# A change to a kernel

A Trainium2 kernel in raw Bass. Each change is traced through the code before it is run; then its result is given, and at the end why.

## The inputs

From the reference program:

~~~python
kernel_name = 'mk_adaln_ffn_d1_seqx_r8_2f0212'
~~~

The reference program's inputs, by name, type and shape:

~~~text
x: float32 [128, 32, 512]
itok_B_78_3631: int32 [128]
L0_cond_log_dt: float32 [32]
L0_cond_C: float32 [32, 64, 2]
L0_cond_log_A_real: float32 [32, 64]
L0_cond_A_imag: float32 [32, 64]
L0_cond_D: float32 [32]
L0_ffn_gate_w: float32 [1376, 512]
L0_ffn_up_w: float32 [1376, 512]
L0_ffn_down_w: float32 [512, 1376]
L0_ffn_gate_w_scale: float32 []
L0_ffn_up_w_scale: float32 []
L0_ffn_down_w_scale: float32 []
L0_ffn_gate_in_scale: float32 []
L0_ffn_up_in_scale: float32 []
L0_ffn_down_in_scale: float32 []
~~~

## The kernel

This version passes the check below. Parts that the changes do not touch are left out, as marked.

~~~python
from contextlib import ExitStack
import math
import numpy as np
import concourse.bass as bass
from concourse import mybir
F32 = mybir.dt.float32
F32R = mybir.dt.float32r
BF16 = mybir.dt.bfloat16
I32 = mybir.dt.int32
U16 = mybir.dt.uint16
ALU = mybir.AluOpType
ACT = mybir.ActivationFunctionType
P = 128
B, C, L = 128, 32, 512
N = 64
I = 1376
HB = 4
NBLK = C // HB
TOK = HB * B
LB = L // P
CH = -(-I // P)
TAIL = I - (CH - 1) * P
PAIRS = (CH + 1) // 2
KA, KB = 16, 32
ANGLE, DECAY, SIN, SIN_HALF = 13, 14, 3, 7
M = KB + KA
JC = C // 2
FIRST = 2
LATE = JC - FIRST
LEN0, UNIT, STEPS = M + 1, M + 1 + 4, M + 1 + 4 + KA
CONSTS = STEPS + M
PADK = P - 1
ROW = 640
K_GROUPS = [slice(0, FIRST), slice(FIRST, 6), slice(6, JC)]
WARM = (1, 1, 8, 2)
EARLY, MIDDLE = 2 * P, 5 * P
READ = 1
EMPTY = 2
UP20 = 2.0 ** 20
HALF_CODE = 2.0 ** -60
Y_SCALE, H_SCALE = 2.0 ** -80, 2.0 ** -20
CODE = 2.0 ** -120
CODES_PER_HIGH, MIDDLE_OF_HIGH = 2.0 ** -4, 2.0 ** -5
HIGH_PER_CODE = 16.0
LOWEST = float(0x8000 + 16 * 0x7E)
TOP = 448.0
MAGIC = 1.5 * 2.0 ** 23
LOG2E = 1.4426950408889634
LN2_HI = 0.693145751953125
LN2_LO = 0.6931471805599453 - LN2_HI
INV_2PI = 1.0 / (2 * math.pi)
TURN = 6.283185
PI2_1 = 6.28125
PI2_2 = 2 * math.pi - PI2_1
PI_IN = 3.1415925
def width(c):
    return P if c < CH - 1 else TAIL
def pair_rows(e):
    return (P, 2) if e < PAIRS - 1 else (TAIL, 1)
def adaln_ffn_kernel(nc, xT, xn, params, scales, unit, stepped, wg_d, wu_d, wd_d, out):
    kfirst = nc.dram_tensor("kfirst_scratch", (HB, ROW), F32, kind="Internal")
    khigh = nc.dram_tensor("khigh_scratch", (C, ROW), F32, kind="Internal")
    klow = nc.dram_tensor("klow_scratch", (C, ROW), F32, kind="Internal")
    first_d = bass.AP(kfirst, 0, [[1, P], [ROW, HB], [1, L]])
    high_d, low_d = (bass.AP(k, 0, [[HB * ROW, NBLK], [1, P], [ROW, HB], [1, L]]) for k in (khigh, klow))
    with ExitStack() as ctx:
        def sb(name, shape, dt=F32):
            return ctx.enter_context(nc.sbuf_tensor(name, shape, dt))
        def sem(name):
            return ctx.enter_context(nc.semaphore(name))
        def bank(name):
            return ctx.enter_context(nc.psum_tensor(name, [P, 512], F32))
        gate_ps = [bank(f"gate_ps{i}") for i in range(2)]
        up_ps = [bank(f"up_ps{i}") for i in range(2)]
        down_ps = [bank(f"down_ps{i}") for i in range(2)]
        y_ps = [bank(f"y_ps{i}") for i in range(2)]
        wg = sb("wg", [P, LB, I], BF16)
        wu = sb("wu", [P, LB, I], BF16)
        wd = sb("wd", [P, CH, L], BF16)
        prm = sb("prm", [P, 6 * JC + CONSTS])
        sl = sb("sl", [P, 6 + B])
        dsk, cst = prm[:, 5 * JC:6 * JC], prm[:, 6 * JC:]
        scl, leni = sl[:, 0:6], sl[:, 6:].bitcast(I32)
        lenf = sb("lenf", [P, B])
        mask = sb("mask", [P, LB, B])
        fac = sb("fac", [P, 10])
        R_GATE, R_UP, S_GATE, S_UP, S_DOWN, R_DOWN, T_UP, D_GATE, D_UP = range(9)
        sm = sb("sm", [P, 40, JC])
        zrow = sb("zrow", [C, P])
        toep_a = sb("toep_a", [P, HB, L])
        th = [sb(f"th{i}", [P, HB, L], F32R) for i in range(2)]
        tl = [sb(f"tl{i}", [P, HB, L], F32R) for i in range(2)]
        xh = [sb(f"xh{i}", [P, 2, L], F32R) for i in range(2)]
        xl = [sb(f"xl{i}", [P, 2, L], F32R) for i in range(2)]
        xt = [sb(f"xt{i}", [P, HB, L]) for i in range(2)]
        res = [sb(f"res{i}", [P, HB, L]) for i in range(2)]
        yv = [sb(f"yv{i}", [P, 2, L]) for i in range(2)]
        yq = [sb(f"yq{i}", [P, 2, LB, TOK], BF16) for i in range(2)]
        sil = [sb(f"sil{i}", [P, TOK]) for i in range(2)]
        hv = [sb(f"hv{i}", [P, 2, TOK]) for i in range(3)]
        hq = [sb(f"hq{i}", [P, CH, TOK], BF16) for i in range(2)]
        def inside(tile, lo, *shape):
            flat = tile[:].rearrange("p a b -> p (a b)")
            flat = flat if flat.dtype == F32 else flat.bitcast(F32)
            flat = flat[:, lo:lo + math.prod(shape)]
            if len(shape) == 3:
                return flat.rearrange("p (j t m) -> p j t m", t=shape[1], m=shape[2])
            return flat.rearrange("p (j m) -> p j m", m=shape[1])
        turns, whole = inside(res[0], 0, JC, M), inside(res[0], JC * M, JC, M)
        wave = inside(res[1], 0, JC, 2, M)
        dec = inside(hq[0], 0, JC, M)
        unit_tile = inside(hq[0], JC * M, 1, P + FIRST * KB)
        one_by_one = unit_tile[:, :, 0:P]
        dsk_first = unit_tile[:, 0, P:].rearrange("p (j b) -> p j b", b=KB)
        by_step = inside(hq[0], JC * M + P + FIRST * KB, LATE, M)[0:LATE]
        decay_t = inside(hq[0], JC * M + P + FIRST * KB + LATE * M, 1, P)[0:LATE]
        gu, gv = inside(hq[1], 0, JC, 2, KA), inside(hq[1], 2 * JC * KA, JC, 2, KA)
        gk = inside(hq[1], 4 * JC * KA, JC, 2, KA)
        krow = inside(hq[1], 6 * JC * KA, C, KB)[0:KA]
        krow_h, krow_l = (t[0:KA].rearrange("p a b -> p (a b)")[:, 0:C * KB].rearrange("p (c b) -> p c b", b=KB)
                          for t in (th[0], tl[0]))
        halves = [slice(0, N), slice(N, P)]
# ... lines 123 to 125 left out
        xt_in = [sem(f"xt_in{i}") for i in range(2)]
        conv_in = [sem(f"conv_in{i}") for i in range(2)]
        copied = [sem(f"copied{i}") for i in range(2)]
        added = [sem(f"added{i}") for i in range(2)]
        xlast_in = sem("xlast_in")
        chain = sem("chain")
        zeros_set, zeros_in, k_stored = sem("zeros_set"), sem("zeros_in"), [sem(f"k_stored{i}") for i in range(len(K_GROUPS))]
        toep_first = [sem(f"toep_first{m}") for m in range(2 * HB)]
# ... lines 134 to 139 left out
        k_ready, k_copied = sem("k_ready"), sem("k_copied")
        k_first, k_split = sem("k_first"), sem("k_split")
# ... lines 142 to 149 left out
        def at_least(eng, s, v):
            if not (isinstance(v, int) and v <= 0):
                eng.wait_ge(s, v)
        def k_in_bank(i, half):
            js = K_GROUPS[i]
            bank, lo = (down_ps, gate_ps, down_ps)[i][half], (0, 0, 2 * KB)[i]
            return bank[0:KA, lo:lo + (js.stop - js.start) * KB].rearrange("p (j b) -> p j b", b=KB)
        def rows_of_k(i, half, rows=krow):
            return rows[:].rearrange("p (j f) b -> p j f b", f=2)[:, K_GROUPS[i], half]
        def late_half(part):
            return slice(FIRST + part * LATE // 2, FIRST + (part + 1) * LATE // 2)
        def arg_in_bank(part):
            return gate_ps[part][:, 0:LATE // 2 * M].rearrange("p (j m) -> p j m", m=M)
        def high(ap):
            return ap.bitcast(U16).rearrange("p a (b s) -> p a b s", s=2)[:, :, :, 1]
        def yq_of(par, h):
            return yq[par][:, :, :, h * B:(h + 1) * B].rearrange("p v k b -> p (v k) b")
        def hq_of(par, e):
            w, k = pair_rows(e)
            return hq[par][0:w, 2 * e:2 * e + k, :]
        def last_bank(t, cols):
            return gate_ps[0] if cols.start else (down_ps[0], down_ps[1], y_ps[0], y_ps[1])[t]
        block = ctx.enter_context(nc.Block())
        @block.sync
        def _(sp):
            sp.dma_start(prm[:], params).then_inc(params_in, 16)
            sp.dma_start(sl[:], scales).then_inc(scales_in, 16)
            sp.wait_ge(zeros_set, 1)
            sp.dma_start(bass.AP(kfirst, 0, [[ROW, HB], [1, PADK]]), zrow[0:HB, 0:PADK]).then_inc(zeros_in, 16)
            for k in (khigh, klow):
                sp.dma_start(bass.AP(k, 0, [[ROW, C], [1, PADK]]), zrow[:, 0:PADK]).then_inc(zeros_in, 16)
            sp.dma_start(unit_tile[:, 0], unit).then_inc(unit_in, 16)
            sp.dma_start(by_step, stepped).then_inc(unit_in, 16)
            def load_x_t(g, par):
                sp.dma_start(xt[par][:], xT[g]).then_inc(xt_in[par], 16)
            def load_toep(g, par):
                sp.dma_start(th[par][:].bitcast(F32), high_d[g]).then_inc(conv_in[par], 16)
                sp.dma_start(tl[par][:].bitcast(F32), low_d[g]).then_inc(conv_in[par], 16)
            def copy_x(g, par):
                sp.dma_start(out[:, bass.ts(g, HB), :], xn[:, bass.ts(g, HB), :]).then_inc(copied[par], 16)
            load_x_t(0, 0)
            load_x_t(1, 1)
            def store_k(b):
                lo, n = 2 * K_GROUPS[b].start, 2 * (K_GROUPS[b].stop - K_GROUPS[b].start)
                sp.wait_ge(k_copied, 2 * b)
                sp.dma_start(bass.AP(khigh, lo * ROW + PADK, [[KB, KA], [ROW, n], [1, KB]]),
                             krow_h[:, lo:lo + n, :].bitcast(F32)).then_inc(k_stored[b], 16)
                sp.wait_ge(k_split, 2 * b)
                sp.dma_start(bass.AP(klow, lo * ROW + PADK, [[KB, KA], [ROW, n], [1, KB]]),
                             krow_l[:, lo:lo + n, :].bitcast(F32)).then_inc(k_stored[b], 16)
            sp.wait_ge(k_first, 2)
            sp.dma_start(bass.AP(kfirst, PADK, [[KB, KA], [ROW, HB], [1, KB]]), krow[:, 0:HB, :]).then_inc(k_stored[0], 16)
            sp.wait_ge(zeros_in, 48)
            sp.wait_ge(k_stored[0], 16)
            for h in range(HB):
                sp.dma_start(toep_a[:, h], first_d[:, h]).then_inc(toep_first[h], 16)
            store_k(1)
            sp.wait_ge(k_stored[1], 32)
            for h in range(HB):
                sp.dma_start(th[1][:, h].bitcast(F32), high_d[1, :, h]).then_inc(toep_first[HB + h], 16)
                sp.dma_start(tl[1][:, h].bitcast(F32), low_d[1, :, h]).then_inc(toep_first[HB + h], 16)
            store_k(2)
            sp.wait_ge(y_ready, HB)
            load_x_t(2, 0)
            sp.wait_ge(k_stored[2], 32)
            load_toep(2, 0)
            copy_x(0, 0)
            for g in range(NBLK - 2):
                if g + 3 < NBLK:
                    sp.wait_ge(y_ready, HB * (g + 2))
                    load_x_t(g + 3, (g + 3) % 2)
                    load_toep(g + 3, (g + 3) % 2)
                if g:
                    sp.wait_ge(added[(g - 1) % 2], 16 * ((g - 1) // 2 + 1))
                copy_x(g + 1, (g + 1) % 2)
            sp.wait_ge(y_ready, HB * (NBLK - 1))
            sp.dma_start(xt[0][:], xn[:, HB * (NBLK - 1):HB * NBLK, :]).then_inc(xlast_in, 16)
            for t, part, cols in LAST_PARTS:
                sp.wait_ge(last_done, t + part + 1)
                sp.dma_start(out[:, HB * (NBLK - 1) + t, cols], xt[0][:, t, cols]).then_inc(stored, 16)
            sp.wait_ge(stored, 16 * len(LAST_PARTS))
        @block.gpsimd
        def _(pool):
            nc.gpsimd.memset(zrow[:], 0.0).then_inc(zeros_set, 1)
            pool.wait_ge(zeros_in, 48)
            pool.wait_ge(scales_in, 16)
            pool.dma_start(wg[:, :, 0:EARLY], wg_d[:, :, 0:EARLY]).then_inc(gate_in, 16)
            pool.dma_start(wu[:, :, 0:EARLY], wu_d[:, :, 0:EARLY]).then_inc(up_in, 16)
            def s(i, n=1):
                return sm[:, i:i + n, :]
            pool.wait_ge(decay_ready, 1)
            nc.gpsimd.tensor_tensor(s(27), s(9), s(9), ALU.mult).then_inc(gain_chain, 1)
            nc.gpsimd.tensor_tensor(s(31, 2), s(37, 2), s(9).broadcast_to([P, 2, JC]), ALU.mult).then_inc(gain_chain, 1)
            pool.wait_ge(gain_chain, 1)
            nc.gpsimd.tensor_tensor(s(27), s(27), s(28), ALU.add).then_inc(norm_ready, 1)
            pool.wait_ge(gain_chain, 2)
            nc.gpsimd.tensor_tensor(s(33), s(31), s(30), ALU.subtract)
            nc.gpsimd.tensor_tensor(s(34), s(29), s(32), ALU.add).then_inc(gain_ready, 1)
            pool.wait_ge(toep_first[HB - 1], 16)
            pool.dma_start(wg[:, :, EARLY:MIDDLE], wg_d[:, :, EARLY:MIDDLE]).then_inc(middle_in, 16)
            pool.dma_start(wu[:, :, EARLY:MIDDLE], wu_d[:, :, EARLY:MIDDLE]).then_inc(middle_in, 16)
            pool.dma_start(wg[:, :, MIDDLE:], wg_d[:, :, MIDDLE:]).then_inc(weights_in, 16)
            pool.dma_start(wu[:, :, MIDDLE:], wu_d[:, :, MIDDLE:]).then_inc(weights_in, 16)
            pool.wait_ge(toep_first[2 * HB - 1], 32)
            pool.dma_start(wd[:, 0:CH - 1, :],
                           wd_d[0:(CH - 1) * P, :].rearrange("(k p) n -> p k n", p=P)).then_inc(down_in, 16)
            pool.dma_start(wd[0:TAIL, CH - 1, :], wd_d[(CH - 1) * P:I, :]).then_inc(down_in, 16)
            def add_to_x(g, par, half):
                at_least(pool, out_done, EMPTY + HB * (g + 1))
                at_least(pool, copied[par], 16 * (half + 1))
                pool.dma_start(out[:, bass.ts(g, HB), :], res[par][:], accum_op=ALU.add).then_inc(added[par], 16)
            add_to_x(0, 0, 0)
            with pool.Fori(0, (NBLK - 4) // 2) as j:
                add_to_x(2 * j + 1, 1, j)
                add_to_x(2 * j + 2, 0, j + 1)
            add_to_x(NBLK - 3, 1, (NBLK - 3) // 2)
            add_to_x(NBLK - 2, 0, (NBLK - 2) // 2)
            pool.wait_ge(added[0], 16 * (NBLK // 2))
            pool.wait_ge(added[1], 16 * (NBLK // 2 - 1))
        @block.scalar
        def _(act):
            act.wait_ge(zeros_set, 1)
            nc.scalar.activation(sil[0][0:C, 0:1], zrow[:, 0:1], ACT.Exp)
            act.wait_ge(params_in, 16)
            act.wait_ge(decay_ready, 1)
            for j in range(FIRST):
                nc.scalar.activation(dec[:, j], cst[:, 0:M], ACT.Exp, scale=sm[:, DECAY, j:j + 1]).then_inc(dec_ready, 1)
            act.wait_ge(turned_ready, 1)
            nc.scalar.copy(decay_t[:, 0], y_ps[0][0:LATE, 0:P]).then_inc(turned_copied, 1)
            act.wait_ge(angle_ready, 1)
            nc.scalar.activation(sm[:, SIN, :], sm[:, ANGLE, :], ACT.Sin)
            nc.scalar.activation(sm[:, SIN_HALF, :], sm[:, ANGLE, :], ACT.Sin, scale=0.5).then_inc(sines_ready, 1)
            def waves(i):
                js = K_GROUPS[i]
                act.wait_ge(turns_ready, i + 1)
                nc.scalar.activation(whole[:, js], turns[:, js], ACT.Abs).then_inc(abs_turns_ready, 1)
                nc.scalar.activation(wave[:, js, 1], turns[:, js], ACT.Sin, scale=-TURN)
                act.wait_ge(abs_turns_ready, i + 1)
                nc.scalar.activation(wave[:, js, 0], whole[:, js], ACT.Sin, bias=cst[:, M:M + 1],
                                     scale=-TURN).then_inc(wave_ready, 1)
            def copy_k(i):
                for half in range(2):
                    act.wait_ge(k_ready, 2 * i + half + 1)
                    nc.scalar.copy(rows_of_k(i, half, krow_h), k_in_bank(i, half)).then_inc(k_copied, 1)
            waves(0)
            for part in range(2):
                act.wait_ge(dec_arg_ready, part + 1)
                nc.scalar.activation(dec[:, late_half(part)], arg_in_bank(part), ACT.Exp).then_inc(dec_ready, 1)
            act.wait_ge(fac_ready, 1)
            nc.scalar.activation(sil[0][:, 0:1], fac[:, 0:1], ACT.Silu)
            waves(1)
            waves(2)
            copy_k(1)
            def high_x(g, par, half, pair):
                at_least(act, xt_in[par], 16 * (half + 1))
                at_least(act, y_ready, HB * (g - 1) + 2 * pair + 2)
                nc.scalar.copy(xh[pair][:], xt[par][:, 2 * pair:2 * pair + 2]).then_inc(x_high, 1)
            def code_y(g, par, h):
                m = HB * g + h
                at_least(act, yv_done, m + 1)
                at_least(act, up_ready, CH * (g - 1))
                values = high(yv[h % 2][:]).rearrange("p v (k b) -> p (v k) b", k=LB)
                nc.scalar.activation(yq_of(par, h).bitcast(U16), values, ACT.Copy, bias=MIDDLE_OF_HIGH,
                                     scale=CODES_PER_HIGH).then_inc(y_coded, 1)
            def code_h(g, par, e, n):
                w, k = pair_rows(e)
                at_least(act, prod_done, n)
                if e == 0:
                    at_least(act, down_ready, READ + HB * (g - 1))
                nc.scalar.activation(hq_of(par, e).bitcast(U16), high(hv[e % 3][0:w, 0:k]), ACT.Copy,
                                     bias=MIDDLE_OF_HIGH, scale=CODES_PER_HIGH).then_inc(h_coded, 1)
            def down_scaled(g, par, half, t):
                if t == 0:
                    at_least(act, copied[par], 16 * (half + 1))
                at_least(act, down_ready, READ + HB * g + t + 1)
                from_bank = y_ps[t % 2] if isinstance(g, int) and g == NBLK - 2 and t >= 2 else down_ps[t % 2]
                nc.scalar.activation(res[par][:, t, :], from_bank[:], ACT.Copy,
                                     scale=fac[:, S_DOWN:S_DOWN + 1]).then_inc(out_done, 1)
            def slots(g, par, half, first, ahead):
                for c in range(CH):
                    n = CH * g + c
                    b = (par + c) % 2
                    w = width(c)
                    at_least(act, gate_ready, n + 1)
                    at_least(act, prod_done, n - 1)
                    nc.scalar.activation(sil[b][0:w, :], gate_ps[b][0:w, :], ACT.Silu,
                                         scale=fac[0:w, S_GATE:S_GATE + 1]).then_inc(silu_done, 1)
                    if c in OUT_SLOTS[:-1] and not first:
                        down_scaled(g - 1, 1 - par, half - (1 - par), OUT_SLOTS.index(c))
                    if c == 1 and not first:
                        code_h(g - 1, 1 - par, PAIRS - 1, n - 1)
                    if c and c % 2 == 0:
                        code_h(g, par, c // 2 - 1, n)
                    if ahead and c in CODE_PLAN:
                        code_y(g + 1, 1 - par, CODE_PLAN[c])
                    if ahead == 2 and c in HIGH_PLAN:
                        high_x(g + 2, par, half + 1, HIGH_PLAN[c])
                    if c == OUT_SLOTS[-1] and not first:
                        down_scaled(g - 1, 1 - par, half - (1 - par), HB - 1)
            act.wait_ge(scales_ready, 1)
            for h in range(HB):
                code_y(0, 0, h)
                if h < 2:
                    act.wait_ge(xt_in[1], 16)
                    nc.scalar.copy(xh[h][:], xt[1][:, 2 * h:2 * h + 2]).then_inc(x_high, 1)
            copy_k(2)
            slots(0, 0, 0, True, 2)
            act.wait_ge(k_stored[0], 16)
            for j in range((NBLK - 4) // 2):
                slots(2 * j + 1, 1, j, False, 2)
                slots(2 * j + 2, 0, j + 1, False, 2)
            slots(NBLK - 3, 1, NBLK // 2 - 2, False, 2)
            slots(NBLK - 2, 0, NBLK // 2 - 1, False, 1)
            slots(NBLK - 1, 1, NBLK // 2 - 1, False, 0)
            code_h(NBLK - 1, 1, PAIRS - 1, CH * NBLK)
        @block.tensor
        def _(pe):
            pe.wait_ge(params_in, 16)
            def unit_terms(i):
                js = K_GROUPS[i]
                for half in range(2):
                    row = slice(N * half, N * half + 1)
                    unit_row = cst[row, UNIT:UNIT + KA]
                    if i == 0:
                        nc.tensor.matmul(k_in_bank(0, half), unit_row, dsk_first[row], start=True, stop=False)
                    else:
                        nc.tensor.matmul(k_in_bank(i, half)[:, :, 0], unit_row, dsk[row, js],
                                         start=False, stop=True).then_inc(k_ready, 1)
            def k_of(i):
                js = K_GROUPS[i]
                pe.wait_ge(g_ready, i + 1)
                for j in range(js.start, js.stop):
                    for t in range(2):
                        for half, rows in enumerate(halves):
                            last = i == 0 and j == js.stop - 1 and t == 1
                            mm = nc.tensor.matmul(k_in_bank(i, half)[:, j - js.start], gk[rows, j, t],
                                                  wave[rows, j, t, 0:KB], start=(i > 0 and j == js.start and t == 0),
                                                  stop=last)
                            if last:
                                mm.then_inc(k_ready, 1)
                if i:
                    unit_terms(i)
            def warm_small(count):
                for n in range(count):
                    nc.tensor.matmul(y_ps[n % 2][:, 0:6 * JC + CONSTS], prm[:, 0:P], prm[:], start=True, stop=True)
            def warm(count):
                for n in range(count):
                    nc.tensor.matmul(y_ps[n % 2][:], wg[:, 0, 0:P], wg[:, 0:2, 0:EARLY], start=True, stop=True)
            pe.wait_ge(unit_in, 32)
            pe.wait_ge(decay_ready, 1)
            nc.tensor.matmul(y_ps[0][0:LATE, 0:P], sm[:, DECAY, FIRST:], one_by_one[:, 0], start=True,
                             stop=True).then_inc(turned_ready, 1)
            pe.wait_ge(turned_copied, 1)
            for part in range(2):
                js = slice(part * LATE // 2, (part + 1) * LATE // 2)
                nc.tensor.matmul(arg_in_bank(part), decay_t[:, 0], by_step[:, js], start=True,
                                 stop=True).then_inc(dec_arg_ready, 1)
            unit_terms(0)
# ... lines 408 to 414 left out
            def conv_first(h):
                pe.wait_ge(toep_first[h], 16)
                if h == 0:
                    pe.wait_ge(xt_in[0], 16)
                at_least(pe, yv_done, h - 1)
                for d in (0, 1, 3, 2):
                    last = nc.tensor.matmul(y_ps[h % 2][:, d * P:L], toep_a[:, h, d * P:(d + 1) * P],
                                            xt[0][:, h, 0:L - d * P], start=(d == 0), stop=(d == 2))
                last.then_inc(y_ready, 1)
            def conv(g, par, half, h, distances):
                m = HB * g + h
                if distances[0] == 0:
                    if isinstance(m, int) and m < 2 * HB:
                        pe.wait_ge(toep_first[m], 32)
                    elif h == 0:
                        at_least(pe, conv_in[par], 32 * half)
                    at_least(pe, x_split, 2 * (g - 1) + h // 2 + 1)
                    at_least(pe, yv_done, m - 1)
                for d in distances:
                    for n, (taps, xs) in enumerate(((th, xh), (th, xl), (tl, xh))):
                        last = nc.tensor.matmul(y_ps[h % 2][:, d * P:L], taps[par][:, h, d * P:(d + 1) * P],
                                                xs[h // 2][:, h % 2, 0:L - d * P], start=(d == 0 and n == 0),
                                                stop=(d == 2 and n == 2))
                if d == 2:
                    last.then_inc(y_ready, 1)
            def down_part(g, par, c):
                for t, k in DOWN_ORDER[HB * c:HB * (c + 1)]:
                    w = width(k)
                    if t == 0:
                        at_least(pe, hq_ready, PAIRS * g + k // 2 + 1)
                    if k == 0:
                        at_least(pe, out_done, EMPTY + HB * g + t - 1)
                    mm = nc.tensor.matmul(down_ps[t % 2][:], hq[par][0:w, k, t * P:(t + 1) * P],
                                          wd[0:w, k, :], start=(k == 0), stop=(k == CH - 1))
                    if k == CH - 1:
                        mm.then_inc(down_ready, 1)
            def wide_down_part(g, par, c):
                lo = sum(WIDE_COUNTS[:c])
                for t, k in WIDE_ORDER[lo:lo + WIDE_COUNTS[c]]:
                    w = width(k)
                    if t == 0:
# ... lines 456 to 458 left out
                    if k == 0 and t >= 2:
                        pe.wait_ge(yv_done, HB * NBLK)
                    mm = nc.tensor.matmul((y_ps if t >= 2 else down_ps)[t % 2][:], hq[par][0:w, k, t * P:(t + 1) * P],
                                          wd[0:w, k, :], start=(k == 0), stop=(k == CH - 1))
                    if k == CH - 1:
                        mm.then_inc(down_ready, 1)
            def by_channel(h):
                pe.wait_ge(yq_ready, h + 1)
                cols = slice(h * B, (h + 1) * B)
                for c in range(2):
                    for ps, wt, version, ready in ((gate_ps, wg, 0, gate_ready), (up_ps, wu, 1, up_ready)):
                        for k in range(LB):
                            mm = nc.tensor.matmul(ps[c][:, cols], wt[:, k, c * P:(c + 1) * P],
                                                  yq[0][:, version, k, cols], start=(k == 0), stop=(k == LB - 1))
                        if h == HB - 1:
                            mm.then_inc(ready, 1)
            def beside(g, par, half, c, down, ahead):
                for step, h, distances in CONV_PLAN.get(c, ()):
                    if step <= ahead and (down or (step, h) != (1, 1)):
                        conv(g + step, (par + step) % 2, half + (1 if step == 2 else par), h, distances)
                if down and not ahead:
                    wide_down_part(g - 1, 1 - par, c)
                elif down:
                    down_part(g - 1, 1 - par, c)
            def slots(g, par, half, down, ahead):
                for c in range(CH):
                    n = CH * g + c
                    b = (par + c) % 2
                    w = width(c)
                    if not (isinstance(n, int) and n < 2):
                        if c * P == MIDDLE and not down:
                            pe.wait_ge(weights_in, 32)
                        at_least(pe, silu_done, n - 1)
                        at_least(pe, prod_done, n - 1)
                        for lo, hi in (((0, HB - 1), (HB - 1, HB)) if c == 0 else ((0, HB),)):
                            if c == 0 and hi == HB:
                                beside(g, par, half, c, down, ahead)
                            if c == 0:
                                at_least(pe, yq_ready, HB * g + hi)
                            cols = slice(lo * B, hi * B)
                            for ps, wt, version, ready in ((gate_ps, wg, 0, gate_ready), (up_ps, wu, 1, up_ready)):
                                for k in range(LB):
                                    mm = nc.tensor.matmul(ps[b][0:w, cols], wt[:, k, c * P:c * P + w],
                                                          yq[par][:, version, k, cols], start=(k == 0), stop=(k == LB - 1))
                                if hi == HB:
                                    mm.then_inc(ready, 1)
                    if c or not down:
                        beside(g, par, half, c, down, ahead)
            for h in range(HB):
                conv_first(h)
            k_of(2)
            pe.wait_ge(k_split, 2)
            pe.wait_ge(up_in, 16)
            by_channel(0)
            conv(1, 1, 0, 0, [0, 1, 3, 2])
            by_channel(1)
            conv(1, 1, 0, 1, [0, 1, 3, 2])
            by_channel(2)
            by_channel(3)
            pe.wait_ge(middle_in, 32)
            slots(0, 0, 0, False, 2)
            pe.wait_ge(k_split, 2 * (len(K_GROUPS) - 1))
            pe.wait_ge(down_in, 32)
            with pe.Fori(0, (NBLK - 4) // 2) as j:
                slots(2 * j + 1, 1, j, True, 2)
                slots(2 * j + 2, 0, j + 1, True, 2)
            slots(NBLK - 3, 1, (NBLK - 3) // 2, True, 2)
            slots(NBLK - 2, 0, (NBLK - 2) // 2, True, 1)
            slots(NBLK - 1, 1, None, True, 0)
            full = slice(0, L)
            for t, chunks, cols in ((0, range(6), full), (1, range(6), full), (0, range(6, 8), full), (1, range(6, 8), full),
                                    (2, range(6), full), (0, range(8, CH), full), (1, range(8, CH), full),
                                    (2, range(6, CH), full), (3, range(CH), slice(0, 3 * P)),
                                    (3, range(CH), slice(3 * P, L))):
                for k in chunks:
# ... lines 534 to 536 left out
                    if k == 0:
                        pe.wait_ge(out_done, EMPTY + HB * (NBLK - 2) + t + 1)
                    mm = nc.tensor.matmul(last_bank(t, cols)[:, cols], hq[1][0:w, k, t * P:(t + 1) * P],
                                          wd[0:w, k, cols], start=(k == 0), stop=(k == CH - 1))
                    if k == CH - 1:
                        mm.then_inc(down_ready, 1)
        @block.vector
        def _(dve):
            v = nc.vector
            done = [0]
            def did(ins):
                done[0] += 1
                ins.then_inc(chain, 1)
                return done[0]
            def after(tag):
                dve.wait_ge(chain, tag)
            def link(ins):
                after(did(ins))
            def s(i, n=1):
                return sm[:, i:i + n, :]
            def f(i):
                return fac[:, i:i + 1]
            def sc(i):
                return scl[:, i:i + 1]
            v.memset(fac[:], 0.0).then_inc(out_done, EMPTY)
            dve.wait_ge(params_in, 16)
            pr = prm[:, 0:5 * JC].rearrange("p (f h) -> p f h", f=5)
            ai, cc = pr[:, 2:3, :], pr[:, 3:5, :]
# ... lines 565 to 570 left out
            def both(ap):
                return ap.broadcast_to([P, 2, JC])
# ... lines 573 to 587 left out
            e = did(v.tensor_scalar(eq, er, 1.0 / math.factorial(7), None, ALU.mult))
            dve.wait_ge(scales_in, 16)
            v.reciprocal(f(R_GATE), sc(0))
            after(e)
# ... lines 592 to 616 left out
            a = did(v.tensor_scalar(s(17), s(15), float(KB), None, ALU.mult))
            dve.wait_ge(decay_ready, 1)
            b = did(v.tensor_scalar(x, decay, -87.0, None, ALU.max))
            def in_steps(ap):
                return ap.rearrange("p j (t m) -> p j t m", m=KA)
            def tau_by_j(js):
                return r[:, :, js].rearrange("p t (j o) -> p j t o", o=1).broadcast_to([P, js.stop - js.start, 3, KA])
            def steps(js):
                table = cst[:, STEPS:CONSTS].rearrange("p (o t m) -> p o t m", o=1, m=KA)
                return table.broadcast_to([P, js.stop - js.start, 3, KA])
            def decayed(i):
                js = K_GROUPS[i]
                n = js.stop - js.start
                dve.wait_ge(wave_ready, i + 1)
                dve.wait_ge(dec_ready, FIRST if i == 0 else FIRST + 2)
                return did(v.tensor_tensor(wave[:, js], wave[:, js],
                                           dec[:, js].rearrange("p j (t m) -> p j t m", t=1).broadcast_to([P, n, 2, M]),
                                           ALU.mult))
# ... lines 635 to 664 left out
            v.tensor_scalar(two_x.bitcast(I32), kx, 127.0, 2.0 ** 23, ALU.add, ALU.mult)
            dve.wait_ge(norm_ready, 1)
            c = did(v.reciprocal(norm, norm))
            after(b)
# ... lines 669 to 671 left out
            v.tensor_tensor(rt_x, rx, two_x, ALU.mult)
            dve.wait_ge(gain_ready, 1)
            after(c)
            c = did(v.tensor_tensor(h, h, both(norm), ALU.mult))
            after(b)
            b = did(v.scalar_tensor_tensor(qx, qx, 1.0 / math.factorial(2), rx, ALU.add, ALU.mult))
            dve.wait_ge(sines_ready, 1)
            a = did(v.scalar_tensor_tensor(cos1, s(SIN_HALF), -2.0, s(SIN_HALF), ALU.mult, ALU.mult))
            after(b)
# ... lines 681 to 697 left out
            def pair_by_j(ap, js, m):
                n = js.stop - js.start
                return ap[:, :, js].rearrange("p (o t) j -> p j t o", t=1).broadcast_to([P, n, 2, m])
            def g_of(i):
                js = K_GROUPS[i]
                w = damped[i]
                after(a)
                after(w)
                v.tensor_tensor(gu[:, js], wave[:, js, :, KB:], pair_by_j(s(38), js, KA), ALU.mult)
                w = did(v.tensor_tensor(gv[:, js], wave[:, js, :, KB:], pair_by_j(s(39), js, KA), ALU.mult))
                after(w)
                v.tensor_tensor(gk[:, js, 0], gu[:, js, 0], gv[:, js, 1], ALU.add)
                v.tensor_tensor(gk[:, js, 1], gv[:, js, 0], gu[:, js, 1], ALU.subtract).then_inc(g_ready, 1)
            g_of(0)
            js = K_GROUPS[1]
            w = did(v.tensor_tensor(in_steps(turns[:, js]), tau_by_j(js), steps(js), ALU.mult))
            last = did(v.tensor_copy(lenf[:], leni))
            after(w)
            w = did(v.tensor_scalar(whole[:, js], turns[:, js], MAGIC, MAGIC, ALU.add, ALU.subtract))
            for half in range(2):
                dve.wait_ge(k_ready, half + 1)
                v.tensor_copy(rows_of_k(0, half), k_in_bank(0, half)).then_inc(k_first, 1)
            after(w)
            v.tensor_tensor(turns[:, js], turns[:, js], whole[:, js], ALU.subtract).then_inc(turns_ready, 1)
            js = K_GROUPS[2]
            w = did(v.tensor_tensor(in_steps(turns[:, js]), tau_by_j(js), steps(js), ALU.mult))
            after(last)
# ... lines 725 to 728 left out
            after(w)
            v.tensor_tensor(turns[:, js], turns[:, js], whole[:, js], ALU.subtract).then_inc(turns_ready, 1)
            damped.append(decayed(1))
            g_of(1)
            v.tensor_scalar(mask[:, 2, :], lenf[:], cst[:, LEN0 + 2:LEN0 + 3], HALF_CODE, ALU.is_gt, ALU.mult)
            v.tensor_scalar(mask[:, 3, :], lenf[:], cst[:, LEN0 + 3:LEN0 + 4], HALF_CODE, ALU.is_gt, ALU.mult).then_inc(scales_ready, 1)
            damped.append(decayed(2))
            g_of(2)
            dve.wait_ge(scales_ready, 1)
            masked = mask[:].rearrange("p k b -> p (k b)")
            def low_k(i):
                for half in range(2):
                    dve.wait_ge(k_copied, 2 * (i - 1) + half + 1)
                    v.tensor_tensor(rows_of_k(i, half, krow_l), k_in_bank(i, half),
                                    rows_of_k(i, half, krow_h).bitcast(F32), ALU.subtract).then_inc(k_split, 1)
            def low_x(g, pair):
                at_least(dve, x_high, 2 * (g - 1) + pair + 1)
                v.tensor_tensor(xl[pair][:], xt[g % 2][:, 2 * pair:2 * pair + 2], xh[pair][:].bitcast(F32),
                                ALU.subtract).then_inc(x_split, 1)
            def scale_y(g, h):
                m = HB * g + h
                q = h % 2
                at_least(dve, y_ready, m + 1)
                at_least(dve, y_coded, m - 1)
                v.scalar_tensor_tensor(yv[q][:, 0, :], y_ps[q][:], f(D_GATE), masked, ALU.mult, ALU.mult)
                v.scalar_tensor_tensor(yv[q][:, 1, :], y_ps[q][:], f(D_UP), masked, ALU.mult,
                                       ALU.mult).then_inc(yv_done, 1)
            def bound_y(g, par, h):
                at_least(dve, y_coded, HB * g + h + 1)
                codes = yq_of(par, h).bitcast(U16)
                v.tensor_scalar(codes, codes, HIGH_PER_CODE, LOWEST, ALU.mult, ALU.min).then_inc(y_bounded, 1)
            def finish_y(g, par, h):
                at_least(dve, y_bounded, HB * g + h + 1)
                v.tensor_scalar(yq_of(par, h), yq_of(par, h), Y_SCALE / CODE, TOP * Y_SCALE, ALU.mult,
                                ALU.min).then_inc(yq_ready, 1)
            def product(n, m, par, c):
                b, w = (par + c) % 2, width(c)
                at_least(dve, silu_done, n + 1)
                at_least(dve, up_ready, n + 1)
                if c % 2 == 0:
                    at_least(dve, h_coded, m - 2)
                v.scalar_tensor_tensor(hv[c // 2 % 3][0:w, c % 2], sil[b][0:w, :], fac[0:w, S_UP:S_UP + 1],
                                       up_ps[b][0:w, :], ALU.mult, ALU.mult).then_inc(prod_done, 1)
            def bound_h(m, par, e):
                at_least(dve, h_coded, m + 1)
                codes = hq_of(par, e).bitcast(U16)
                v.tensor_scalar(codes, codes, HIGH_PER_CODE, LOWEST, ALU.mult, ALU.min).then_inc(h_bounded, 1)
            def finish_h(m, par, e):
                at_least(dve, h_bounded, m + 1)
                v.tensor_scalar(hq_of(par, e), hq_of(par, e), H_SCALE / CODE, TOP * H_SCALE, ALU.mult,
                                ALU.min).then_inc(hq_ready, 1)
            def residual(t, ps, part, cols):
                if t == 0:
                    dve.wait_ge(xlast_in, 16)
                dve.wait_ge(down_ready, READ + HB * (NBLK - 1) + t + part + 1)
                v.scalar_tensor_tensor(xt[0][:, t, cols], ps[:, cols], f(S_DOWN), xt[0][:, t, cols],
                                       ALU.mult, ALU.add).then_inc(last_done, 1)
            def slots(g, par, ahead, first):
                for c in range(CH):
                    n = CH * g + c
                    m = PAIRS * g + c // 2
                    product(n, m, par, c)
                    if c == 1 and not first:
                        bound_h(PAIRS * g - 1, 1 - par, PAIRS - 1)
                        finish_h(PAIRS * g - 1, 1 - par, PAIRS - 1)
                    if ahead and c in SCALE_PLAN:
                        scale_y(g + 1, SCALE_PLAN[c])
                    if c and c % 2 == 0:
                        bound_h(m - 1, par, c // 2 - 1)
                    if ahead and c in FINISH_PLAN:
                        bound_y(g + 1, 1 - par, FINISH_PLAN[c])
                    if c and c % 2 == 0:
                        finish_h(m - 1, par, c // 2 - 1)
                    if ahead and c in FINISH_PLAN:
                        finish_y(g + 1, 1 - par, FINISH_PLAN[c])
                    if ahead == 2 and c in LOW_PLAN:
                        low_x(g + 2, LOW_PLAN[c])
                    if c == CH - 1 and ahead == 2:
                        scale_y(g + 2, 0)
# ... lines 808 to 823 left out
            low_k(2)
            dve.wait_ge(k_ready, 2 * len(K_GROUPS))
            slots(0, 0, 2, True)
            for g in range(1, NBLK - 2):
# ... lines 828 to 835 left out
CONV_PLAN = {
# ... lines 837 to 840 left out
SCALE_PLAN = {0: 1, 3: 2, 5: 3}
CODE_PLAN = {0: 0, 1: 1, 4: 2, 6: 3}
FINISH_PLAN = {1: 0, 2: 1, 5: 2, 7: 3}
HIGH_PLAN = {4: 0, 8: 1}
LOW_PLAN = {5: 0, 9: 1}
OUT_SLOTS = [5, 7, 9, 10]
DOWN_ORDER = [(t, k) for tiles, chunks in (((0, 1), range(6)), ((0, 1), range(6, CH)), ((2, 3), range(CH)))
              for t in tiles for k in chunks]
WIDE_ORDER = [(t, k) for chunks in (range(6), range(6, CH)) for t in range(HB) for k in chunks]
WIDE_COUNTS = [4, 8, 6, 6, 5, 4, 4, 3, 2, 2, 0]
LAST_PARTS = [(0, 0, slice(0, L)), (1, 0, slice(0, L)), (2, 0, slice(0, L)),
              (HB - 1, 0, slice(0, 3 * P)), (HB - 1, 1, slice(3 * P, L))]
def trig_constants():
    t = np.zeros((P, CONSTS), np.float32)
    t[:, 0:KB] = np.arange(KB)
    t[:, KB:M] = KB * np.arange(KA)
    t[:, M] = math.pi / 2
    t[:, LEN0:UNIT] = np.arange(P)[:, None] + P * np.arange(LB)[None, :]
    t[:, STEPS:] = np.concatenate([np.arange(KB), np.arange(KA)]) / (2 * math.pi)
    t[0, UNIT] = t[N, UNIT] = 1.0
    return t
def kernel(**inputs):
# ... lines 863 to 866 left out
    xt = x.transpose(1, 2, 0).reshape(NBLK, HB, LB, P, B)[:, :, :, ::-1, :]
    xt = xt.transpose(0, 3, 1, 2, 4).reshape(NBLK, P, HB, L)
    def by_channel(z):
        return z.reshape(JC, 2, N).transpose(1, 2, 0).reshape(P, JC)
# ... lines 871 to 882 left out
    def by_k(w):
        return w.T.reshape(LB, P, I).transpose(1, 0, 2)
# ... lines 885 to 890 left out
    args = [nc.dram_tensor(k, z.shape, mybir.dt.from_np(z.dtype), kind="ExternalInput").ap() for k, z in arrays.items()]
    args.append(nc.dram_tensor("out", (B, C, L), F32, kind="ExternalOutput").ap())
# ... lines 893 to 896 left out
~~~

## The check

Each version is built for the chip and then run in the instruction-level simulator with its race detector on. The run must end, and the outputs must be finite and agree with the reference within bounds. A version can fail by a data race, a semaphore race, a deadlock, NaN or inf, wrong values, a read of memory that it has not written, or a refusal by the build. The simulator fills memory that was never written with NaN and refuses most reads of bytes that still belong to an earlier tile.

## Change 1, to the kernel above

~~~diff
--- before.py
+++ after.py
@@ -58,10 +58,10 @@
 def pair_rows(e):
     return (P, 2) if e < PAIRS - 1 else (TAIL, 1)
 def adaln_ffn_kernel(nc, xT, xn, params, scales, unit, stepped, wg_d, wu_d, wd_d, out):
-    kfirst = nc.dram_tensor("kfirst_scratch", (HB, ROW), F32, kind="Internal")
+    kraw = nc.dram_tensor("kraw_scratch", (C, ROW), F32, kind="Internal")
     khigh = nc.dram_tensor("khigh_scratch", (C, ROW), F32, kind="Internal")
     klow = nc.dram_tensor("klow_scratch", (C, ROW), F32, kind="Internal")
-    first_d = bass.AP(kfirst, 0, [[1, P], [ROW, HB], [1, L]])
+    raw_d = bass.AP(kraw, 0, [[HB * ROW, NBLK], [1, P], [ROW, HB], [1, L]])
     high_d, low_d = (bass.AP(k, 0, [[HB * ROW, NBLK], [1, P], [ROW, HB], [1, L]]) for k in (khigh, klow))
     with ExitStack() as ctx:
         def sb(name, shape, dt=F32):
@@ -90,6 +90,7 @@
         toep_a = sb("toep_a", [P, HB, L])
         th = [sb(f"th{i}", [P, HB, L], F32R) for i in range(2)]
         tl = [sb(f"tl{i}", [P, HB, L], F32R) for i in range(2)]
+        t3 = [sb(f"t3{i}", [P, HB, P]) for i in range(2)]
         xh = [sb(f"xh{i}", [P, 2, L], F32R) for i in range(2)]
         xl = [sb(f"xl{i}", [P, 2, L], F32R) for i in range(2)]
         xt = [sb(f"xt{i}", [P, HB, L]) for i in range(2)]
@@ -175,8 +176,7 @@
             sp.dma_start(prm[:], params).then_inc(params_in, 16)
             sp.dma_start(sl[:], scales).then_inc(scales_in, 16)
             sp.wait_ge(zeros_set, 1)
-            sp.dma_start(bass.AP(kfirst, 0, [[ROW, HB], [1, PADK]]), zrow[0:HB, 0:PADK]).then_inc(zeros_in, 16)
-            for k in (khigh, klow):
+            for k in (kraw, khigh, klow):
                 sp.dma_start(bass.AP(k, 0, [[ROW, C], [1, PADK]]), zrow[:, 0:PADK]).then_inc(zeros_in, 16)
             sp.dma_start(unit_tile[:, 0], unit).then_inc(unit_in, 16)
             sp.dma_start(by_step, stepped).then_inc(unit_in, 16)
@@ -185,33 +185,36 @@
             def load_toep(g, par):
                 sp.dma_start(th[par][:].bitcast(F32), high_d[g]).then_inc(conv_in[par], 16)
                 sp.dma_start(tl[par][:].bitcast(F32), low_d[g]).then_inc(conv_in[par], 16)
+                sp.dma_start(t3[par][:], raw_d[g, :, :, 3 * P:L]).then_inc(conv_in[par], 16)
             def copy_x(g, par):
                 sp.dma_start(out[:, bass.ts(g, HB), :], xn[:, bass.ts(g, HB), :]).then_inc(copied[par], 16)
             load_x_t(0, 0)
             load_x_t(1, 1)
             def store_k(b):
                 lo, n = 2 * K_GROUPS[b].start, 2 * (K_GROUPS[b].stop - K_GROUPS[b].start)
-                sp.wait_ge(k_copied, 2 * b)
-                sp.dma_start(bass.AP(khigh, lo * ROW + PADK, [[KB, KA], [ROW, n], [1, KB]]),
-                             krow_h[:, lo:lo + n, :].bitcast(F32)).then_inc(k_stored[b], 16)
+                sp.wait_ge(k_copied, 4 * b)
+                for table, rows in ((khigh, krow_h[:].bitcast(F32)), (kraw, krow)):
+                    sp.dma_start(bass.AP(table, lo * ROW + PADK, [[KB, KA], [ROW, n], [1, KB]]),
+                                 rows[:, lo:lo + n, :]).then_inc(k_stored[b], 16)
                 sp.wait_ge(k_split, 2 * b)
                 sp.dma_start(bass.AP(klow, lo * ROW + PADK, [[KB, KA], [ROW, n], [1, KB]]),
                              krow_l[:, lo:lo + n, :].bitcast(F32)).then_inc(k_stored[b], 16)
             sp.wait_ge(k_first, 2)
-            sp.dma_start(bass.AP(kfirst, PADK, [[KB, KA], [ROW, HB], [1, KB]]), krow[:, 0:HB, :]).then_inc(k_stored[0], 16)
+            sp.dma_start(bass.AP(kraw, PADK, [[KB, KA], [ROW, HB], [1, KB]]), krow[:, 0:HB, :]).then_inc(k_stored[0], 16)
             sp.wait_ge(zeros_in, 48)
             sp.wait_ge(k_stored[0], 16)
             for h in range(HB):
-                sp.dma_start(toep_a[:, h], first_d[:, h]).then_inc(toep_first[h], 16)
+                sp.dma_start(toep_a[:, h], raw_d[0, :, h]).then_inc(toep_first[h], 16)
             store_k(1)
-            sp.wait_ge(k_stored[1], 32)
+            sp.wait_ge(k_stored[1], 48)
             for h in range(HB):
                 sp.dma_start(th[1][:, h].bitcast(F32), high_d[1, :, h]).then_inc(toep_first[HB + h], 16)
                 sp.dma_start(tl[1][:, h].bitcast(F32), low_d[1, :, h]).then_inc(toep_first[HB + h], 16)
+                sp.dma_start(t3[1][:, h], raw_d[1, :, h, 3 * P:L]).then_inc(toep_first[HB + h], 16)
             store_k(2)
             sp.wait_ge(y_ready, HB)
             load_x_t(2, 0)
-            sp.wait_ge(k_stored[2], 32)
+            sp.wait_ge(k_stored[2], 48)
             load_toep(2, 0)
             copy_x(0, 0)
             for g in range(NBLK - 2):
@@ -250,7 +253,7 @@
             pool.dma_start(wu[:, :, EARLY:MIDDLE], wu_d[:, :, EARLY:MIDDLE]).then_inc(middle_in, 16)
             pool.dma_start(wg[:, :, MIDDLE:], wg_d[:, :, MIDDLE:]).then_inc(weights_in, 16)
             pool.dma_start(wu[:, :, MIDDLE:], wu_d[:, :, MIDDLE:]).then_inc(weights_in, 16)
-            pool.wait_ge(toep_first[2 * HB - 1], 32)
+            pool.wait_ge(toep_first[2 * HB - 1], 48)
             pool.dma_start(wd[:, 0:CH - 1, :],
                            wd_d[0:(CH - 1) * P, :].rearrange("(k p) n -> p k n", p=P)).then_inc(down_in, 16)
             pool.dma_start(wd[0:TAIL, CH - 1, :], wd_d[(CH - 1) * P:I, :]).then_inc(down_in, 16)
@@ -291,6 +294,7 @@
                 for half in range(2):
                     act.wait_ge(k_ready, 2 * i + half + 1)
                     nc.scalar.copy(rows_of_k(i, half, krow_h), k_in_bank(i, half)).then_inc(k_copied, 1)
+                    nc.scalar.copy(rows_of_k(i, half), k_in_bank(i, half)).then_inc(k_copied, 1)
             waves(0)
             for part in range(2):
                 act.wait_ge(dec_arg_ready, part + 1)
@@ -354,7 +358,8 @@
                     nc.scalar.copy(xh[h][:], xt[1][:, 2 * h:2 * h + 2]).then_inc(x_high, 1)
             copy_k(2)
             slots(0, 0, 0, True, 2)
-            act.wait_ge(k_stored[0], 16)
+            for i, stored_k in enumerate(k_stored):
+                act.wait_ge(stored_k, 48 if i else 16)
             for j in range((NBLK - 4) // 2):
                 slots(2 * j + 1, 1, j, False, 2)
                 slots(2 * j + 2, 0, j + 1, False, 2)
@@ -425,12 +430,16 @@
                 m = HB * g + h
                 if distances[0] == 0:
                     if isinstance(m, int) and m < 2 * HB:
-                        pe.wait_ge(toep_first[m], 32)
+                        pe.wait_ge(toep_first[m], 48)
                     elif h == 0:
-                        at_least(pe, conv_in[par], 32 * half)
+                        at_least(pe, conv_in[par], 48 * half)
                     at_least(pe, x_split, 2 * (g - 1) + h // 2 + 1)
                     at_least(pe, yv_done, m - 1)
                 for d in distances:
+                    if d == 3:
+                        nc.tensor.matmul(y_ps[h % 2][:, 3 * P:L], t3[par][:, h, :], xt[par][:, h, 0:P], start=False,
+                                         stop=False)
+                        continue
                     for n, (taps, xs) in enumerate(((th, xh), (th, xl), (tl, xh))):
                         last = nc.tensor.matmul(y_ps[h % 2][:, d * P:L], taps[par][:, h, d * P:(d + 1) * P],
                                                 xs[h // 2][:, h % 2, 0:L - d * P], start=(d == 0 and n == 0),
@@ -508,6 +517,7 @@
                 conv_first(h)
             k_of(2)
             pe.wait_ge(k_split, 2)
+            pe.wait_ge(k_copied, 4)
             pe.wait_ge(up_in, 16)
             by_channel(0)
             conv(1, 1, 0, 0, [0, 1, 3, 2])
@@ -518,6 +528,7 @@
             pe.wait_ge(middle_in, 32)
             slots(0, 0, 0, False, 2)
             pe.wait_ge(k_split, 2 * (len(K_GROUPS) - 1))
+            pe.wait_ge(k_copied, 4 * (len(K_GROUPS) - 1))
             pe.wait_ge(down_in, 32)
             with pe.Fori(0, (NBLK - 4) // 2) as j:
                 slots(2 * j + 1, 1, j, True, 2)
@@ -738,7 +749,7 @@
             masked = mask[:].rearrange("p k b -> p (k b)")
             def low_k(i):
                 for half in range(2):
-                    dve.wait_ge(k_copied, 2 * (i - 1) + half + 1)
+                    dve.wait_ge(k_copied, 4 * (i - 1) + 2 * half + 1)
                     v.tensor_tensor(rows_of_k(i, half, krow_l), k_in_bank(i, half),
                                     rows_of_k(i, half, krow_h).bitcast(F32), ALU.subtract).then_inc(k_split, 1)
             def low_x(g, pair):
~~~

### Trace

1. The diff, in order.
 - `kfirst` becomes `kraw`, a `(C, ROW)` DRAM table. `raw_d` has the shape of `high_d`.
 - New SBUF pair `t3`, each `[P, HB, P]` F32.
 - SP zeroes three C-row tables on `zeros_in`.
 - `load_toep` gains a third DMA on `conv_in`.
 - `store_k` waits `4 * b`, stores khigh and kraw, then klow.
 - Block 0 reads `raw_d[0, :, h]`, and block 1 gains `t3[1]` on `toep_first`. Waits of 32 become 48 on SP, Pool and PE.
 - `copy_k` on ACT makes two copies per half, each incrementing `k_copied`.
 - ACT waits for all `k_stored` before the `j` loop.
 - `conv` at d == 3 issues one fp32 matmul from `t3` and `xt`.
 - PE waits `k_copied` at 4 and at 8.
 - `low_k` waits `4 * (i - 1) + 2 * half + 1`.

2. DRAM contents. Row c of kraw holds zeros at 0..126 and k at 127..638. The largest read index is 127 + 511 = 638, below 640. Group 0 covers j 0:2, channels 0..3; group 1 covers channels 4..11; group 2 covers 12..31. Block 1 reads channels 4..7 after `k_stored[1]` reaches 48 (three DMAs). Block 2 reads 8..11, and later blocks follow `k_stored[2]` at 48. `zeros_in` at 48 still counts three DMAs. Every byte read is written first.

3. Operands of `t3`. `raw_d[g, :, :, 3 * P:L]` is [128, 4, 128], matching `t3[par]`. `raw_d[1, :, h, 3 * P:L]` is [128, 128], matching `t3[1][:, h]`. Both steps inside SBUF stay within a partition. Stationary and moving operands are both F32, 128 by 128, and the output is columns 384..511 of one bank. The d == 0 matmul started the bank, so `start=False` adds onto set bits.

4. Semaphore totals. `toep_first[4..7]` receives 3 × 16 = 48. `conv_in[0]` reaches 48 for block 2 with half = 1, 96 for block 4 and 144 for block 6. For parity 1, block 3 needs 48 and block 7 needs 144. The next load of a parity follows `y_ready` of the block that used it, so two loads never mix their counts. The Pool wait at 48 is reachable.

5. Does PE read `xt[par]` before it arrives? PE now reads it directly but waits only `x_split`. That increment comes from `low_x`, which waits `x_high`, and ACT waited on `xt_in[par]` before that copy. The arrival is ordered transitively for both pairs.

6. Does a later load overwrite `xt` under the new read? `load_x_t(g + 3)` waits `y_ready` at `HB * (g + 2)`: g = 0 gives 8, so block 1 is complete before `xt[1]` is replaced. The final load of `xn` waits 28, after block 6 used `xt[0]`. The d == 2 matmul that increments comes after d == 3 in the printed orders; the Trainium skill says matmuls complete in program order (TensorE page). `t3` has the same cover. Closed. Most of CONV_PLAN is left out.

7. `krow` lifetime. It lies in `hq[1]` at floats 1536..2559, 10240 bytes of 11264. gu, gv and gk end at 1536. ACT writes channels 4..31 there, and group 0's DMA reads channels 0..3. The next writer is `code_h` for g = 1, after ACT's waits at 16, 48 and 48. SP reaches `store_k(2)` once `k_copied` is 8 and `k_split` is 4, both produced before either engine's later slots, so no cycle forms. `th[0]` and `tl[0]` are overwritten only after `k_stored[2]` is 48.

8. Space. The old buffers sum to 193940 bytes per partition; `t3` adds 4096, giving 198036 against about 212992. It fits.

9. `k_copied` by hand. For i = 1: high half 0 → 1, raw half 0 → 2, high half 1 → 3, raw half 1 → 4. For i = 2 the values are 5, 6, 7, 8. `low_k(1)` waits 1 and 3, `low_k(2)` waits 5 and 7, so the `krow_h` values exist. SP's 4 and 8 cover the raw copies. PE's 4 covers reuse of `gate_ps` by `by_channel`, and its 8 covers `down_ps` before the down matmuls.

10. Who shares a bank now? At `k_copied` = 1, DVE is released to read `k_in_bank(1, 0)`, that is `gate_ps[0][0:16, 0:256]`. ACT's next instruction, `nc.scalar.copy(rows_of_k(i, half), k_in_bank(i, half))`, reads the same bank and partitions. Is there an edge between them? DVE's wait at 1 does not cover the increment to 2, and ACT waits on nothing of DVE's before that copy. Neither direction is ordered.

11. The same happens for i = 1 half 1 at value 3 (`gate_ps[1]`), and for i = 2 at values 5 and 7 in `down_ps[0]` and `down_ps[1]`. Before the change ACT moved on to the other half, hence the other bank, when DVE was released. The placement of `low_k(1)` is left out; `low_k(2)` is printed and shows the overlap by itself.

12. Does it matter when both only read? The Trainium skill's PSUM page states that ScalarE-read with VectorE-read on one bank × quadrant raises `PSUM_COLLISION`, and colliding readers mostly get wrong data. Partitions 0..15 are one quadrant. Plain byte-level race rules would let two reads through, so the outcome depends on the detector treating banks as that page does; the check's category of bank conflicts points that way.

13. Weighing. Counts, lifetimes, shapes and space hold, and the new fp32 matmul is covered by `x_split` and `y_ready`. The remaining fault is the unordered ACT and DVE access to one PSUM bank, present at four places with the release placed directly before the raw copy. The forecast is a reported PSUM bank conflict; the uncertainty is whether a pair of reads is reported.

Verdict before the run: it fails with a data race (chance of passing: 37 in 100).

### Result

The version failed with a data race.

~~~text
PsumBankConflict: PSUM bank conflict (core 0): DVE READ(gate_ps0) and the earlier Activation READ(gate_ps0) both use PSUM bank 0, partitions 0-31, and nothing orders them: the earlier instruction is Activation instruction #20 and engine DVE is only synchronized with Activation instructions through #19.
Prior Instruction I-266 : ACT TensorCopy out=[dt.float32@hq1_set+1664:[[2816, 16], [64, 4], [1, 32]]] in=[dt.float32@gate_ps0_set:[[512, 16], [1, 128]]]  update:S[k_copied]++1
Current Instruction I-2650 : DVE TensorTensor wait:S[k_copied]>=1 out=[dt.float32r@tl0_set+128:[[2048, 16], [64, 4], [1, 32]]] in=[dt.float32@gate_ps0_set:[[512, 16], [1, 128]], dt.float32@th0_set+128:[[2048, 16], [64, 4], [1, 32]]] op=AluOpType.subtract  update:S[k_split]++1
~~~

## Trying a fix

Steps 10 and 11 found it: Activation #20 is the raw copy from gate_ps0, and DVE's `S[k_copied]>=1` covers only the copy through #19. `low_k` must wait for each half's second copy, 2 and 4, then 6 and 8; one line mends all four places.

~~~diff
--- before.py
+++ after.py
@@ -750,5 +750,5 @@
             def low_k(i):
                 for half in range(2):
-                    dve.wait_ge(k_copied, 4 * (i - 1) + 2 * half + 1)
+                    dve.wait_ge(k_copied, 4 * (i - 1) + 2 * half + 2)
                     v.tensor_tensor(rows_of_k(i, half, krow_l), k_in_bank(i, half),
                                     rows_of_k(i, half, krow_h).bitcast(F32), ALU.subtract).then_inc(k_split, 1)
~~~

Each subtraction now follows both ACT reads of its bank, while ACT's next copy uses the other half's bank. The raw copy directly follows the high copy on ACT with no wait between them, so the higher count adds no cycle; 8 is the final total and is reachable. No space changes. The remaining risk is a second fault around the new `t3` matmul, whose distance plan is partly left out, but `x_split` and `y_ready` likely cover it. Passing is expected. Chance of passing: 88 in 100.

The patched version passed the check.

The run confirms that the patched version passes; it was not run on a chip. The patch cures the fault: each subtraction follows both ACT reads of its bank. It gives up starting a subtraction before that half's raw copy ends, and keeps the whole change. Another place is that raw copy, which could wait for the half's `k_split`; no run tested this, and whether ACT would then wait in a cycle rests on left-out lines, among them the placement of `low_k(1)`. "ACT's next copy uses the other half's bank" holds after half 0; half 1 ends that `copy_k` call.

## Why change 1 failed

The deciding rule is that a wait on a count covers a bank read only when the counted increments include one made by that read, by a later instruction of the same engine that completes after it, or by an instruction that is ordered after the read through another wait. The Trainium skill's PSUM page makes two reads matter: a ScalarE read with a VectorE read on one bank and quadrant raises `PSUM_COLLISION`, and most colliding reads return wrong data. In the original kernel `copy_k` read each half's bank once, and that read carried the awaited increment. A chip would be harmed when the two reads overlap (not run).

The trace in hindsight. Steps 9 and 10 decided it: the wait leaves out the raw copy.

Step 10 is false in "`gate_ps[0][0:16, 0:256]`": group 1 has 6 - 2 = 4 values of j, times 32 gives columns 0:128, as the message's `[1, 128]` shows. The bank and quadrant are unchanged, so the finding stands. Step 10's "ACT waits on nothing of DVE's before that copy" is also too wide: `waves(1)` and `waves(2)` wait on DVE's `turns_ready` earlier, but none of ACT's waits before that copy is on the subtract in `low_k`.

Step 11's "ACT moved on to the other half" holds for half 0; after half 1 ACT left that `copy_k` call.

Step 12 is wrong to cite "the check's category of bank conflicts": the printed check lists no such category, and the result files this one under a data race. The result settles step 12's doubt: the checker reports two reads. The other three places in step 11 follow from the printed waits but were not reported; the patched line covers all four.

Step 5 rests on left-out lines for block 1's `low_x`, and step 6 on the left-out part of `CONV_PLAN`.

To carry over. When a PSUM access is added on one engine after an increment that releases another engine to the same bank and quadrant, check that the awaited value covers it, or that the added access is ordered after the other engine's. Two reads, one by ScalarE and one by VectorE, need such an order too.
